# A change to a kernel

A Trainium2 kernel in Tile for eight cores. Each change is traced through the code before it is run; then its result is given, and at the end why.

## The inputs

From the reference program:

~~~python
kernel_name = 'mk_flamingo_gated_d1_seqx_r4_4e4fe0'
~~~

The reference program's inputs, by name, type and shape, before any split over the cores:

~~~text
x: bfloat16 [2, 1024, 256]
ctx_768: bfloat16 [2, 64, 192]
g_xattn: bfloat16 [1]
g_ffn: bfloat16 [1]
L0_xattn_g_x: bfloat16 [256]
L0_xattn_b_x: bfloat16 [256]
L0_xattn_g_c: bfloat16 [192]
L0_xattn_b_c: bfloat16 [192]
L0_xattn_Wq: bfloat16 [256, 1024]
L0_xattn_Wk: bfloat16 [192, 1024]
L0_xattn_Wv: bfloat16 [192, 1024]
L0_xattn_Wo: bfloat16 [1024, 256]
L0_ffn_router_w: bfloat16 [256, 8]
L0_ffn_router_b: bfloat16 [8]
L0_ffn_w1: bfloat16 [8, 256, 512]
L0_ffn_b1: bfloat16 [8, 512]
L0_ffn_w2: bfloat16 [8, 512, 256]
L0_ffn_b2: bfloat16 [8, 256]
L0_ffn_sw1: bfloat16 [2, 256, 512]
L0_ffn_sb1: bfloat16 [2, 512]
L0_ffn_sw2: bfloat16 [2, 512, 256]
L0_ffn_sb2: bfloat16 [2, 256]
~~~

## The kernel

This version passes the check below.

~~~python
import contextlib
import concourse.tile as tile
import concourse.bass as bass
from concourse import mybir
from concourse.libnrt import PhysicalAddress, get_dma_mask_from_physical, logical_to_physical_core_id
BF = mybir.dt.bfloat16
F32 = mybir.dt.float32
A = mybir.AluOpType
AF = mybir.ActivationFunctionType
AX = mybir.AxisListType
EPS = 1e-5
def input_shard_spec():
    return {
        "x": ("core_a", ("core_b", "hbm"), None),
        "ctx_768": ("core_a", None, None),
    }
def kernel(tc, ins, outs):
    nc = tc.nc
    out = outs[0]
    x_d, ctx_d = ins["x"], ins["ctx_768"]
    I = lambda n: ins["L0_xattn_" + n]
    Fi = lambda n: ins["L0_ffn_" + n]
    mm = nc.tensor.matmul
    V, S, G, T = nc.vector, nc.scalar, nc.gpsimd, nc.tensor
    SY = nc.sync
    with tc.sbuf_pool(name="sb", bufs=1) as sb:
        x_sb = sb.tile([128, 2, 256], BF, name="x_sb")
        SY.dma_start(out=x_sb[:], in_=x_d[0].rearrange("(p t) d -> p t d", t=2))
        c_sb = sb.tile([64, 192], BF, name="c_sb")
        S.dma_start(out=c_sb[:], in_=ctx_d[0])
        vx = sb.tile([128, 2, 2], F32, name="vx")
        vc = sb.tile([96, 2, 2], F32, name="vc")
        vcb = sb.tile([96, 2, 2], BF, name="vcb")
        for i in range(2):
            G.dma_start(out=vx[:, i, :], in_=I(("g_x", "b_x")[i])[:].rearrange("(p j) -> p j", j=2))
        wq = sb.tile([128, 2, 1024], BF, name="wq")
        SY.dma_start(out=wq[:], in_=I("Wq").rearrange("(p j) m -> p j m", j=2))
        for i in range(2):
            SY.dma_start(out=vcb[:, i, :], in_=I(("g_c", "b_c")[i])[:].rearrange("(p j) -> p j", j=2))
        wk = sb.tile([96, 2, 1024], BF, name="wk")
        SY.dma_start(out=wk[:], in_=I("Wk").rearrange("(p j) m -> p j m", j=2))
        tgr = sb.tile([128, 2], BF, name="tgr")
        SY.dma_start(out=tgr[:, 0:1], in_=ins["g_xattn"][:].unsqueeze(0).broadcast_to([128, 1]))
        SY.dma_start(out=tgr[:, 1:2], in_=ins["g_ffn"][:].unsqueeze(0).broadcast_to([128, 1]))
        wv = sb.tile([96, 2, 1024], BF, name="wv")
        SY.dma_start(out=wv[:], in_=I("Wv").rearrange("(p j) m -> p j m", j=2))
        wo = sb.tile([128, 8, 256], BF, name="wo")
        for hf in range(2):
            SY.dma_start(out=wo[64 * hf:64 * hf + 64],
                         in_=I("Wo")[512 * hf:512 * hf + 512].rearrange("(q p) d -> p q d", p=64))
        warm = sb.tile([128, 512], BF, name="warm")
        V.memset(warm[:], 0.0)
        epst = sb.tile([128, 2], F32, name="epst")
        V.memset(epst[:, 0:1], EPS * EPS)
        V.memset(epst[:, 1:2], EPS)
        idb = sb.tile([128, 128], BF, name="idb")
        V.memset(idb[:], 1.0)
        G.affine_select(out=idb[:], in_=idb[:], pattern=[[-1, 128]], compare_op=A.is_equal,
                        fill=0.0, base=0, channel_multiplier=1)
        mhalf = sb.tile([128, 2], F32, name="mhalf")
        G.memset(mhalf[:], -0.5)
        iota = sb.tile([128, 8], F32, name="iota")
        G.iota(iota[:], pattern=[[1, 8]], base=0, channel_multiplier=0, allow_small_or_imprecise_dtypes=True)
        blk = sb.tile([128, 128], BF, name="blk")
        V.memset(blk[:], 0.0)
        V.memset(blk[0:64, 0:64], 1.0)
        V.memset(blk[64:128, 64:128], 1.0)
        vB = sb.tile([128, 8, 128], BF, name="vB")
        V.memset(vB[:], 0.0)
        cT = sb.tile([10, 256], BF, name="cT")
        G.memset(cT[:], 1.0)
        every = sb.tile([128, 2, 7, 256], BF, name="every")
        V.memset(every[:, 0], 0.0)
        negm = sb.tile([128, 2, 2, 64], BF, name="negm")
        V.memset(negm[:], 0.0)
        sel0 = sb.tile([128, 8], BF, name="sel0")
        sel = sb.tile([128, 4, 2, 64], BF, name="sel")
        G.tensor_tensor(out=sel0[:], in0=idb[:, 0:8], in1=idb[:, 64:72], op=A.add)
        G.tensor_copy(out=sel[:], in_=sel0[:].rearrange("p (a b) -> p b a", a=2).unsqueeze(3).broadcast_to([128, 4, 2, 64]))
        G.memset(every[:, 1], 0.0)
        S.preload_act_table_set("natural_log_exp_and_others")
        rbb = sb.tile([128, 8], BF, name="rbb")
        SY.dma_start(out=rbb[:], in_=Fi("router_b")[:].unsqueeze(0).broadcast_to([128, 8]))
        rw = sb.tile([128, 2, 8], BF, name="rw")
        SY.dma_start(out=rw[:], in_=Fi("router_w").rearrange("(p j) e -> p j e", j=2))
        b1r = sb.tile([10, 512], BF, name="b1r")
        SY.dma_start(out=b1r[0:2, :], in_=Fi("sb1")[:])
        SY.dma_start(out=b1r[2:10, :], in_=Fi("b1")[:])
        w1s = sb.tile([128, 2, 2, 512], BF, name="w1s")
        SY.dma_start(out=w1s[:], in_=Fi("sw1").rearrange("e (p j) h -> p e j h", j=2))
        b2r = sb.tile([10, 256], BF, name="b2r")
        SY.dma_start(out=b2r[0:8, :], in_=Fi("b2")[:])
        SY.dma_start(out=b2r[8:10, :], in_=Fi("sb2")[:])
        w2s = sb.tile([128, 2, 4, 256], BF, name="w2s")
        SY.dma_start(out=w2s[:], in_=Fi("sw2").rearrange("e (k p) d -> p e k d", p=128))
        w1t, w2t = [], []
        for g in range(4):
            a = sb.tile([128, 2, 2, 512], BF, name=f"w1_{g}")
            b = sb.tile([128, 2, 4, 256], BF, name=f"w2_{g}")
            SY.dma_start(out=a[:], in_=Fi("w1")[2 * g:2 * g + 2].rearrange("e (p j) h -> p e j h", j=2))
            SY.dma_start(out=b[:], in_=Fi("w2")[2 * g:2 * g + 2].rearrange("e (k p) d -> p e k d", p=128))
            w1t.append(a)
            w2t.append(b)
        W1 = lambda e: w1s[:, e] if e < 2 else w1t[(e - 2) // 2][:, e % 2]
        W2 = lambda e: w2s[:, e] if e < 2 else w2t[(e - 2) // 2][:, e % 2]
        def stats(src, dst, nm):
            np_ = src.shape[0]
            st = sb.tile([np_, 6], F32, name=nm + "st")
            V.bn_stats(out=st[:], in_=src)
            V.bn_aggr(out=dst, in_=st[:])
        E = mybir.EngineType
        with tc.psum_pool(name="psA", bufs=1) as ps, contextlib.ExitStack() as order:
            def bank(nm, shape=(128, 512), dt=F32, tag="b", bufs=4):
                return ps.tile(list(shape), dt, name=nm, tag=tag, bufs=bufs)
            def small(nm, shape, dt):
                return ps.tile(list(shape), dt, name=nm, tag="tr", bufs=3)
            idle = bank("idle", tag="f", bufs=1)
            def fill(n, cols=128):
                for _ in range(n):
                    mm(idle[:, 0:cols], lhsT=warm[:, 0:128], rhs=warm[:, 0:cols], start=True, stop=True)
            def rstd(mv, scale, eps):
                ln = sb.tile(list(mv.shape), F32, name="ln")
                S.activation(out=ln[:], in_=mv, func=AF.Ln, scale=scale, bias=eps)
                S.activation(out=mv, in_=ln[:], func=AF.Exp, scale=-0.5)
            order.enter_context(tc.manual_schedule(engines={E.PE, E.DVE, E.Activation}))
            fill(8, 512)
            mvx = sb.tile([128, 2, 2], F32, name="mvx")
            mvc = sb.tile([64, 2], F32, name="mvc")
            xn = sb.tile([128, 2, 256], BF, name="xn")
            xnT = sb.tile([128, 2, 256], BF, name="xnT")
            cn = sb.tile([64, 192], BF, name="cn")
            cnT = sb.tile([96, 2, 64], BF, name="cnT")
            stx = sb.tile([128, 2, 6], F32, name="stx")
            def norm_x(t):
                V.tensor_scalar(out=xn[:, t, :], in0=x_sb[:, t, :], scalar1=mvx[:, t, 0:1], scalar2=mvx[:, t, 1:2],
                                op0=A.subtract, op1=A.mult)
            def turn_x(t):
                px = [small("px", [128, 128], BF) for j in range(2)]
                for j in range(2):
                    T.transpose(out=px[j][:], in_=xn[:, t, j::2], identity=idb[:])
                V.tensor_scalar(out=xnT[:, 0, t * 128:(t + 1) * 128], in0=px[0][:],
                                scalar1=vx[:, 0, 0:1], scalar2=vx[:, 1, 0:1], op0=A.mult, op1=A.add)
                S.activation(out=xnT[:, 1, t * 128:(t + 1) * 128], in_=px[1][:], func=AF.Identity,
                             bias=vx[:, 1, 1:2], scale=vx[:, 0, 1:2])
            G.tensor_copy(out=vc[:], in_=vcb[:])
            V.bn_stats(out=stx[:, 0, :], in_=x_sb[:, 0, :])
            V.bn_aggr(out=mvx[:, 0, :], in_=stx[:, 0, :])
            rstd(mvx[:, 0, 1:2], 1.0 + EPS, epst[:, 0:1])
            stats(c_sb[:], mvc[:], "c")
            rstd(mvc[:, 1:2], 1.0, epst[0:64, 1:2])
            V.bn_stats(out=stx[:, 1, :], in_=x_sb[:, 1, :])
            norm_x(0)
            V.bn_aggr(out=mvx[:, 1, :], in_=stx[:, 1, :])
            V.tensor_scalar(out=cn[:], in0=c_sb[:], scalar1=mvc[:, 0:1], scalar2=mvc[:, 1:2],
                            op0=A.subtract, op1=A.mult)
            turn_x(0)
            rstd(mvx[:, 1, 1:2], 1.0 + EPS, epst[:, 0:1])
            qT = sb.tile([128, 8, 256], BF, name="qT")
            kT = sb.tile([128, 8, 64], BF, name="kT")
            def queries(t, half, evac):
                pq = bank("pq", (128, 4, 128))
                for i in range(4):
                    m = half * 4 + i
                    for j in range(2):
                        mm(pq[:, i, :], lhsT=wq[:, j, m * 128:(m + 1) * 128], rhs=xnT[:, j, t * 128:(t + 1) * 128],
                           start=(j == 0), stop=(j == 1))
                for i in range(0, 4, 4 // len(evac)):
                    n = 4 // len(evac)
                    m = half * 4 + i
                    evac[i // n](out=qT[:, m:m + n, t * 128:(t + 1) * 128], in_=pq[:, i:i + n, :])
            def keys():
                pk = bank("pk", (128, 8, 64))
                for m in range(8):
                    for j in range(2):
                        mm(pk[:, m, :], lhsT=wk[:, j, m * 128:(m + 1) * 128], rhs=cnT[:, j, :],
                           start=(j == 0), stop=(j == 1))
                S.copy(out=kT[:], in_=pk[:])
            def values(hh, evac):
                pv = small("pv", [128, 512], F32)
                r = slice(64 * hh, 64 * hh + 64)
                for j in range(2):
                    mm(pv[r, :], lhsT=cnT[:, j, :], rhs=wv[:, j, hh * 512:(hh + 1) * 512], start=(j == 0),
                       stop=(j == 1), tile_position=(0, 64 * hh))
                return lambda: evac(out=vB[r, :, r], in_=pv[r, :].rearrange("p (a b) -> p a b", b=64))
            pc = small("pc", [96, 2, 64], BF)
            for j in range(2):
                T.transpose(out=pc[:, j, :], in_=cn[:, j::2], identity=idb[0:64, 0:64])
            for j in range(2):
                V.tensor_scalar(out=cnT[:, j, :], in0=pc[:, j, :], scalar1=vc[:, 0, j:j + 1],
                                scalar2=vc[:, 1, j:j + 1], op0=A.mult, op1=A.add)
            queries(0, 0, [S.copy])
            norm_x(1)
            queries(0, 1, [V.tensor_copy])
            keys()
            turn_x(1)
            nmT = sb.tile([128, 2, 128], BF, name="nmT")
            aT = sb.tile([128, 2, 2, 4, 128], BF, name="aT")
            oT = sb.tile([128, 2, 4, 256], BF, name="oT")
            oS = sb.tile([128, 2, 4, 2, 64], BF, name="oS")
            psm, pT, pd, po, ls, sS = {}, {}, {}, {}, {}, {}
            def scores(t, parities):
                for s in parities:
                    psm[t, s] = bank("psm", (128, 8, 64))
                for p in range(8):
                    for s in parities:
                        r = slice(64 * s, 64 * s + 64)
                        mm(psm[t, s][:, p, :], lhsT=qT[r, p, t * 128:(t + 1) * 128], rhs=kT[r, p, :],
                           start=True, stop=True, tile_position=(64 * s, 0))
            def row_max(t, s):
                V.tensor_reduce(out=negm[:, t, s, 0:8], in_=psm[t, s][:], axis=AX.X, op=A.max, negate=True)
            def turn_max(t, s, evac):
                pn = small("pn", [64, 128], BF)
                T.transpose(out=pn[:], in_=negm[:, t, s], identity=idb[:])
                evac(out=nmT[64 * s:64 * s + 64, t, :], in_=pn[:])
            def scores_T(t, s):
                pT[t, s] = bank("pT", (128, 4, 128))
                r = slice(64 * s, 64 * s + 64)
                for m in range(4):
                    for hf in range(2):
                        mm(pT[t, s][64 * hf:64 * hf + 64, m, :], lhsT=kT[r, hf * 4 + m, :],
                           rhs=qT[r, hf * 4 + m, t * 128:(t + 1) * 128], start=(m == 0), stop=False,
                           tile_position=(64 * s, 64 * hf), skip_group_check=True)
            def probs(t, s):
                for m in range(4):
                    mm(pT[t, s][:, m, :], lhsT=sel[64 * s:64 * s + 64, m].rearrange("p a b -> p (a b)"),
                       rhs=nmT[64 * s:64 * s + 64, t, :], start=False, stop=(m == 3), tile_position=(64 * s, 0),
                       skip_group_check=True)
            def exps(t, s):
                S.activation(out=aT[:, t, s], in_=pT[t, s][:], func=AF.Exp, scale=0.125)
            def sums(t, s):
                pd[t, s] = small("pd", [128, 4, 128], F32)
                mm(pd[t, s][:], lhsT=blk[:], rhs=aT[:, t, s], start=True, stop=True)
            def weigh(t, s):
                po[t, s] = bank("po", (128, 4, 128))
                for m in range(4):
                    mm(po[t, s][:, m, :], lhsT=vB[:, 2 * m + s, :], rhs=aT[:, t, s, m, :], start=True, stop=True)
            def weigh_rows(t):
                pd[t] = small("pd", [128, 2, 4, 2], F32)
                for s in range(2):
                    for m in range(4):
                        mm(pd[t][:, s, m, :], lhsT=aT[:, t, s, m, :], rhs=blk[:, ::64], start=True, stop=True)
                for s in range(2):
                    po[t, s] = small("po", [128, 4, 2, 64], F32)
                    for m in range(4):
                        mm(po[t, s][:, m], lhsT=aT[:, t, s, m, :], rhs=vB[:, 2 * m + s, :], start=True, stop=True)
                recs = sb.tile([128, 2, 4, 2], F32, name="recs")
                V.reciprocal(out=recs[:], in_=pd[t][:])
                for s in range(2):
                    V.tensor_tensor(out=oS[:, s], in0=po[t, s][:], in1=recs[:, s].unsqueeze(3).broadcast_to([128, 4, 2, 64]),
                                    op=A.mult)
            def turn_rows(t, s, evac):
                pt = small("pt", [128, 4, 128], BF)
                for m in range(4):
                    T.transpose(out=pt[:, m, :], in_=oS[:, s, m].rearrange("p a b -> p (a b)"), identity=idb[:])
                evac(out=oT[:, s, :, t * 128:(t + 1) * 128], in_=pt[:])
            def log_sums(t, s):
                ls[t, s] = sb.tile([128, 4, 128], F32, name=f"ls{t}{s}")
                S.activation(out=ls[t, s][:], in_=pd[t, s][:], func=AF.Ln)
            def take_sums(t, s):
                sS[t, s] = sb.tile([128, 4, 128], F32, name=f"sS{t}{s}")
                S.activation(out=sS[t, s][:], in_=ls[t, s][:], func=AF.Exp, scale=-1.0)
            def normalize(t, s):
                V.tensor_tensor(out=oT[:, s, :, t * 128:(t + 1) * 128], in0=po[t, s][:], in1=sS[t, s][:], op=A.mult)
            x2 = sb.tile([128, 2, 256], F32, name="x2")
            xfT = sb.tile([128, 2, 256], BF, name="xfT")
            mvf = sb.tile([128, 2, 2], F32, name="mvf")
            pw = {}
            def project(t, s):
                if s == 0:
                    pw[t] = bank("pw", (128, 256), tag="f", bufs=1) if t == 0 else small("pw", [128, 256], F32)
                for m in range(4):
                    mm(pw[t][:], lhsT=oT[:, s, m, t * 128:(t + 1) * 128], rhs=wo[:, 2 * m + s, :],
                       start=(s == 0 and m == 0), stop=(s == 1 and m == 3))
            def residual(t):
                V.scalar_tensor_tensor(out=x2[:, t, :], in0=pw[t][:], scalar=tg[:, 0:1], in1=x_sb[:, t, :],
                                       op0=A.mult, op1=A.add)
            def moments(t):
                stats(x2[:, t, :], mvf[:, t, :], f"f{t}")
                V.tensor_scalar(out=mvf[:, t, 1:2], in0=mvf[:, t, 1:2], scalar1=EPS, scalar2=None, op0=A.add)
                G.tensor_tensor(out=mvf[:, t, 1:2], in0=mvf[:, t, 1:2], in1=mhalf[:, 0:1], op=A.pow)
            xfs = {}
            def norm(t):
                xfs[t] = sb.tile([128, 256], BF, name=f"xf{t}")
                V.tensor_scalar(out=xfs[t][:], in0=x2[:, t, :], scalar1=mvf[:, t, 0:1], scalar2=mvf[:, t, 1:2],
                                op0=A.subtract, op1=A.mult)
            def turn_norm(t, evac):
                pf = small("pf", [128, 2, 128], BF)
                for j in range(2):
                    T.transpose(out=pf[:, j, :], in_=xfs[t][:, j::2], identity=idb[:])
                evac(out=xfT[:, :, t * 128:(t + 1) * 128], in_=pf[:])
            tg = sb.tile([128, 2], F32, name="tg")
            htg2 = sb.tile([128, 1], F32, name="htg2")
            gdum = sb.tile([128, 1], F32, name="gdum")
            b1T = sb.tile([128, 4, 10], F32, name="b1T")
            def tanh_gates():
                V.tensor_scalar(out=tg[:], in0=tg[:], scalar1=1.0, scalar2=None, op0=A.add)
                V.reciprocal(out=tg[:], in_=tg[:])
                V.tensor_scalar(out=tg[:], in0=tg[:], scalar1=-2.0, scalar2=1.0, op0=A.mult, op1=A.add)
                V.tensor_scalar(out=htg2[:], in0=tg[:, 1:2], scalar1=0.5, scalar2=None, op0=A.mult)
            scores(0, (0, 1))
            row_max(0, 0)
            row_max(0, 1)
            values(0, S.copy)()
            scores_T(0, 0)
            turn_max(0, 0, S.copy)
            take_v = values(1, V.tensor_copy)
            turn_max(0, 1, V.tensor_copy)
            V.tensor_scalar(out=tg[:], in0=tgr[:], scalar1=40.0, scalar2=None, op0=A.min)
            S.activation(out=tg[:], in_=tg[:], func=AF.Exp, scale=2.0)
            take_v()
            probs(0, 0)
            exps(0, 0)
            scores_T(0, 1)
            probs(0, 1)
            exps(0, 1)
            tanh_gates()
            sums(0, 0)
            log_sums(0, 0)
            fill(3)
            sums(0, 1)
            log_sums(0, 1)
            take_sums(0, 0)
            queries(1, 0, [V.tensor_copy])
            weigh(0, 0)
            take_sums(0, 1)
            normalize(0, 0)
            weigh(0, 1)
            queries(1, 1, [S.copy])
            pbt = small("pbt", [128, 4, 10], BF)
            for k in range(4):
                T.transpose(out=pbt[:, k, :], in_=b1r[0:10, k * 128:(k + 1) * 128], identity=idb[0:10, 0:10])
            normalize(0, 1)
            V.tensor_copy(out=b1T[:], in_=pbt[:])
            project(0, 0)
            scores(1, (0, 1))
            row_max(1, 0)
            project(0, 1)
            scores_T(1, 0)
            turn_max(1, 0, S.copy)
            residual(0)
            stats(x2[:, 0, :], mvf[:, 0, :], "f0")
            rstd(mvf[:, 0, 1:2], 1.0, epst[:, 1:2])
            row_max(1, 1)
            probs(1, 0)
            exps(1, 0)
            norm(0)
            scores_T(1, 1)
            turn_max(1, 1, S.copy)
            turn_norm(0, V.tensor_copy)
            acc = sb.tile([128, 2, 256], F32, name="acc")
            outb = sb.tile([128, 2, 256], BF, name="outb")
            comb = sb.tile([128, 2, 8], F32, name="comb")
            with tc.sbuf_pool(name="hb", bufs=6) as hb:
                hs = {}
                def gelu(e, h, ph, ks):
                    for i, k in enumerate(ks):
                        S.activation(out=h[:, k, :], in_=ph[:, i, :], func=AF.Gelu, bias=b1T[:, k, e:e + 1])
                def up(e, t=None, later=False):
                    n = 256 if t is None else 128
                    rhs = xfT[:] if t is None else xfT[:, :, t * 128:(t + 1) * 128]
                    hs[e, t] = h = hb.tile([128, 4, n], BF, name="h", tag="h")
                    per = 512 // n
                    for q in range(4 // per):
                        ph = bank("ph", (128, per, n))
                        for i in range(per):
                            k = q * per + i
                            for j in range(2):
                                mm(ph[:, i, :], lhsT=W1(e)[:, j, k * 128:(k + 1) * 128], rhs=rhs[:, j, :],
                                   start=(j == 0), stop=(j == 1))
                        if later:
                            return lambda: gelu(e, h, ph, range(per))
                        gelu(e, h, ph, range(q * per, q * per + per))
                cbs, rt = {}, {}
                def router(t):
                    pr = small("prt", [128, 8], F32)
                    for j in range(2):
                        mm(pr[:], lhsT=xfT[:, j, t * 128:(t + 1) * 128], rhs=rw[:, j, :], start=(j == 0), stop=(j == 1))
                    gt = sb.tile([128, 8], F32, name=f"gt{t}")
                    V.tensor_tensor(out=gt[:], in0=pr[:], in1=rbb[:], op=A.add)
                    mx = sb.tile([128, 8], F32, name=f"mx{t}")
                    V.max(out=mx[:], in_=gt[:])
                    ix = sb.tile([128, 8], mybir.dt.uint32, name=f"ix{t}")
                    V.max_index(out=ix[:], in_max=mx[:], in_values=gt[:])
                    ixf = sb.tile([128, 2], F32, name=f"ixf{t}")
                    V.tensor_copy(out=ixf[:], in_=ix[:, 0:2])
                    rt[t] = mx, ixf, sb.tile([128, 4], F32, name=f"pe{t}")
                    V.tensor_scalar(out=rt[t][2][:, 0:1], in0=mx[:, 0:1], scalar1=mx[:, 1:2], scalar2=None, op0=A.subtract)
                def weights(t):
                    mx, ixf, pe = rt[t]
                    S.activation(out=pe[:, 1:2], in_=pe[:, 0:1], func=AF.Tanh, scale=0.5)
                    V.tensor_scalar(out=pe[:, 2:3], in0=pe[:, 1:2], scalar1=0.5, scalar2=0.5, op0=A.mult, op1=A.add)
                    V.tensor_scalar(out=pe[:, 3:4], in0=pe[:, 1:2], scalar1=-0.5, scalar2=0.5, op0=A.mult, op1=A.add)
                    o1 = sb.tile([128, 8], F32, name=f"o1{t}")
                    V.tensor_scalar(out=o1[:], in0=iota[:], scalar1=ixf[:, 0:1], scalar2=pe[:, 2:3], op0=A.is_equal, op1=A.mult)
                    o2 = sb.tile([128, 8], F32, name=f"o2{t}")
                    V.tensor_scalar(out=o2[:], in0=iota[:], scalar1=ixf[:, 1:2], scalar2=pe[:, 3:4], op0=A.is_equal, op1=A.mult)
                    V.tensor_tensor(out=o1[:], in0=o1[:], in1=o2[:], op=A.add)
                    V.tensor_scalar(out=comb[:, t, :], in0=o1[:], scalar1=tg[:, 1:2], scalar2=None, op0=A.mult)
                    cbs[t] = cb = sb.tile([128, 8], BF, name=f"cb{t}")
                    V.tensor_scalar(out=cb[:], in0=o1[:], scalar1=2.0, scalar2=None, op0=A.mult)
                def turn_comb(t):
                    pct = small("pct", [8, 128], BF)
                    T.transpose(out=pct[:], in_=cbs[t][:], identity=idb[:])
                    V.tensor_copy(out=cT[0:8, t * 128:(t + 1) * 128], in_=pct[:])
                def shared(t):
                    mm(ysh[:, t, :], lhsT=cT[:, t * 128:(t + 1) * 128], rhs=b2r[:], start=False, stop=True,
                       skip_group_check=True)
                    V.scalar_tensor_tensor(out=acc[:, t, :], in0=ysh[:, t, :], scalar=htg2[:, 0:1], in1=acc[:, t, :],
                                           op0=A.mult, op1=A.add)
                ysh = bank("ysh", (128, 2, 256), tag="f", bufs=1)
                def down(e, to=None):
                    y = ysh if e < 2 else small("y", [128, 2, 256], F32)
                    ts = range(2) if to is None else [to]
                    for t in ts:
                        h = hs[e, to]
                        c0 = t * 128 if to is None else 0
                        for k in range(4):
                            mm(y[:, t, :], lhsT=h[:, k, c0:c0 + 128], rhs=W2(e)[:, k, :],
                               start=(k == 0 and (e > 1 or (e == 0 and t == 0))), stop=(k == 3 and e > 1), skip_group_check=True)
                    for t in ts:
                        if e > 1:
                            dst = outb if e == 9 else acc
                            V.scalar_tensor_tensor(out=dst[:, t, :], in0=y[:, t, :], scalar=comb[:, t, e - 2:e - 1],
                                                   in1=(x2 if e == 2 else acc)[:, t, :], op0=A.mult, op1=A.add)
                first = up(0, 0, later=True)
                router(0)
                probs(1, 1)
                exps(1, 1)
                S.activation(out=gdum[:], in_=aT[:, 1, 1, 3, 127:128], func=AF.Gelu)
                first()
                up(1, 0)
                weigh_rows(1)
                up(2, 0)
                turn_rows(1, 0, V.tensor_copy)
                down(0, 0)
                turn_rows(1, 1, V.tensor_copy)
                up(3, 0)
                weights(0)
                down(1, 0)
                project(1, 0)
                project(1, 1)
                residual(1)
                moments(1)
                norm(1)
                work = [(e, 0) for e in range(2, 6)] + [(e, 1) for e in range(6)] + [(6, None), (7, None)] \
                    + [(e, t) for t in range(2) for e in (8, 9)]
                for i, w in enumerate(work):
                    if i + 2 < len(work):
                        up(*work[i + 2])
                    down(*w)
                    if w == (3, 0):
                        turn_norm(1, V.tensor_copy)
                    if w == (4, 0):
                        turn_comb(0)
                        router(1)
                    if w == (5, 0):
                        shared(0)
                    if w == (0, 1):
                        weights(1)
                    if w == (2, 1):
                        turn_comb(1)
                    if w == (3, 1):
                        shared(1)
                order.close()
        out_r = out[:, :, :].flatten().rearrange("(r p t d) -> t p r d", r=8, p=128, t=2)
        with tc.collective(replica_groups=[list(range(8))], shared_outs=[every[:]], sems=2) as cc:
            for arm in tc.SwitchCoreId([mybir.EngineType.Pool], n=128):
                rank = arm.logical % 8
                first = arm.logical - rank
                dst = logical_to_physical_core_id(first)
                pa = PhysicalAddress.from_phys(dst)
                if rank:
                    mask = get_dma_mask_from_physical(arm.pa.phys, dst)
                    for t in range(2):
                        cc.remote_dma(every[:, t, rank - 1, :], outb[:, t, :], remote_sem=cc.sems[t],
                                      pid=pa.pnc, routing_id=pa.rid, dma_engine_mask=mask)
                else:
                    cc.wait_entry_barrier(synchronizes=[every[:]])
                    for t in range(2):
                        inc = sum(get_dma_mask_from_physical(logical_to_physical_core_id(first + r), dst).bit_count()
                                  for r in range(1, 8))
                        cc.wait_inc(cc.sems[t], inc, acquire=[every[:, t]])
        for t in range(2):
            nc.scalar.dma_start(out=out_r[t, :, 0, :], in_=outb[:, t, :])
            nc.sync.dma_start(out=out_r[t, :, 1:8, :], in_=every[:, t])
~~~

## The check

Each version is built for the chip and then run in the instruction-level simulator with its race detector on. The run must end, and the outputs must be finite and agree with the reference within bounds. A version can fail by a data race, a semaphore race, a deadlock, NaN or inf, wrong values, a read of memory that it has not written, or a refusal by the build. The simulator fills memory that was never written with NaN and refuses most reads of bytes that still belong to an earlier tile. Tile gives a tile its slot at its first write; tiles of one tag take their slots in the order in which the code first writes them, while other ready work may be reordered; a deadlock over slots is found when the kernel is built.

## Change 1, to the kernel above

~~~diff
--- before.py
+++ after.py
@@ -114,10 +114,10 @@
                 return ps.tile(list(shape), dt, name=nm, tag=tag, bufs=bufs)
             def small(nm, shape, dt):
                 return ps.tile(list(shape), dt, name=nm, tag="tr", bufs=3)
-            idle = bank("idle", tag="f", bufs=1)
+            idle = [bank("idle", tag="f", bufs=1)]
             def fill(n, cols=128):
                 for _ in range(n):
-                    mm(idle[:, 0:cols], lhsT=warm[:, 0:128], rhs=warm[:, 0:cols], start=True, stop=True)
+                    mm(idle[-1][:, 0:cols], lhsT=warm[:, 0:128], rhs=warm[:, 0:cols], start=True, stop=True)
             def rstd(mv, scale, eps):
                 ln = sb.tile(list(mv.shape), F32, name="ln")
                 S.activation(out=ln[:], in_=mv, func=AF.Ln, scale=scale, bias=eps)
@@ -332,9 +332,9 @@
             normalize(0, 1)
             V.tensor_copy(out=b1T[:], in_=pbt[:])
             project(0, 0)
+            project(0, 1)
             scores(1, (0, 1))
             row_max(1, 0)
-            project(0, 1)
             scores_T(1, 0)
             turn_max(1, 0, S.copy)
             residual(0)
@@ -345,8 +345,13 @@
             exps(1, 0)
             norm(0)
             scores_T(1, 1)
+            idle.append(bank("idle2", tag="f", bufs=1))
+            fill(5)
             turn_max(1, 1, S.copy)
+            fill(5)
             turn_norm(0, V.tensor_copy)
+            probs(1, 1)
+            exps(1, 1)
             acc = sb.tile([128, 2, 256], F32, name="acc")
             outb = sb.tile([128, 2, 256], BF, name="outb")
             comb = sb.tile([128, 2, 8], F32, name="comb")
@@ -385,9 +390,11 @@
                     V.tensor_copy(out=ixf[:], in_=ix[:, 0:2])
                     rt[t] = mx, ixf, sb.tile([128, 4], F32, name=f"pe{t}")
                     V.tensor_scalar(out=rt[t][2][:, 0:1], in0=mx[:, 0:1], scalar1=mx[:, 1:2], scalar2=None, op0=A.subtract)
+                def squash(t):
+                    pe = rt[t][2]
+                    S.activation(out=pe[:, 1:2], in_=pe[:, 0:1], func=AF.Tanh, scale=0.5)
                 def weights(t):
                     mx, ixf, pe = rt[t]
-                    S.activation(out=pe[:, 1:2], in_=pe[:, 0:1], func=AF.Tanh, scale=0.5)
                     V.tensor_scalar(out=pe[:, 2:3], in0=pe[:, 1:2], scalar1=0.5, scalar2=0.5, op0=A.mult, op1=A.add)
                     V.tensor_scalar(out=pe[:, 3:4], in0=pe[:, 1:2], scalar1=-0.5, scalar2=0.5, op0=A.mult, op1=A.add)
                     o1 = sb.tile([128, 8], F32, name=f"o1{t}")
@@ -422,11 +429,10 @@
                             dst = outb if e == 9 else acc
                             V.scalar_tensor_tensor(out=dst[:, t, :], in0=y[:, t, :], scalar=comb[:, t, e - 2:e - 1],
                                                    in1=(x2 if e == 2 else acc)[:, t, :], op0=A.mult, op1=A.add)
+                S.activation(out=gdum[:], in_=aT[:, 1, 1, 3, 127:128], func=AF.Gelu)
                 first = up(0, 0, later=True)
                 router(0)
-                probs(1, 1)
-                exps(1, 1)
-                S.activation(out=gdum[:], in_=aT[:, 1, 1, 3, 127:128], func=AF.Gelu)
+                squash(0)
                 first()
                 up(1, 0)
                 weigh_rows(1)
@@ -456,6 +462,7 @@
                     if w == (5, 0):
                         shared(0)
                     if w == (0, 1):
+                        squash(1)
                         weights(1)
                     if w == (2, 1):
                         turn_comb(1)
~~~

### Trace

1. The diff, in order.
- `idle` becomes a one-element list; `fill` writes `idle[-1]` (PSUM tag "f", one slot).
- `project(0, 1)` moves ahead of `scores(1, (0, 1))`; it touches `pw[0]` (tag "f"), `oT` and `wo`.
- `idle2` is a new tile of tag "f"; two `fill(5)` calls write its columns 0:128.
- `probs(1, 1)` and `exps(1, 1)` move up, behind `turn_norm(0, ...)`; they touch `pT[1,1]` (tag "b"), `sel`, `nmT` and `aT`.
- `squash` takes the Tanh line out of `weights`.
- The `gdum` Gelu moves ahead of `up(0, 0, later=True)`; `squash(0)` stands behind `router(0)`.
- `squash(1)` stands directly before `weights(1)`.

2. The list. `fill(8, 512)` and `fill(3)` run in Python before the append, so `idle[-1]` is the first tile there. Both later `fill(5)` calls come after `idle.append(bank("idle2", tag="f", bufs=1))` and hit `idle2`. The shape is (128, 512) F32, 2048 bytes, one bank. Each matmul has K=128, M=128, N=128 with bf16 operands and an fp32 output. `warm` was set by `V.memset(warm[:], 0.0)`. Nothing reads `idle2`, so its unwritten columns 128:512 cannot surface as NaN.

3. Tag "f" has one slot. First writes in code order are `idle` (fill 8), `pw[0]` (`project(0, 0)`, m=0), `idle2` (first `fill(5)`), and `ysh` (`down(0, 0)`). Does any earlier tile get touched after its successor begins? The last write of `idle` is `fill(3)`, before `project(0, 0)`. The last access of `pw[0]` is `residual(0)`, traced before the append. The last access of `idle2` is the second `fill(5)`, before `down(0, 0)`. The lifetimes are disjoint in program order, and the slot handover carries the release of the earlier tile.

4. Can that handover hang TensorE under the manual order? The first fill waits for `residual(0)` on VectorE. VectorE reaches it after `normalize(0, 1)`, the `b1T` copy and `row_max(1, 0)`. `row_max(1, 0)` needs `psm[1,0]` from `scores(1, ...)`, which TensorE has issued before the fill. `residual(0)` itself needs `project(0, 0)` and `project(0, 1)`, also earlier on TensorE, plus `tg` from `tanh_gates()` much earlier. Every producer precedes the waiting fill, so no cycle forms here.

5. `project(0, 1)` now precedes `scores(1, ...)`. It reads `oT[:, 1, m, 0:128]`, written by `normalize(0, 1)`, which stands above `project(0, 0)`. `normalize(0, 1)` needs `po[0,1]` from `weigh(0, 1)` and `sS[0,1]` from `take_sums(0, 1)`, both earlier. The accumulation in `pw[0]` is 8 matmuls: start at s=0, m=0, stop at s=1, m=3. They are now contiguous, so no other start enters that bank between them.

6. Tag "b", four slots, around the move: `pq(1,0)`, `po00`, `po01`, `pq(1,1)`, `psm10`, `psm11`, `pT10`, `pT11`, then `ph`. `project` for t=0 allocates none of these, so the sequence is unaltered. `psm10` and `psm11` need released slots: `pq(1,0)` is freed by its VectorE copy and `po00` by `normalize(0, 0)`. `pT10` and `pT11` can use those of `po01` and `pq(1,1)`, freed by `normalize(0, 1)` and a ScalarE copy. All those readers come earlier.

7. `probs(1, 1)` moved up. Its inputs are `nmT[64:128, 1, :]`, written by the ScalarE copy of `turn_max(1, 1, S.copy)`, and `negm[:, 1, 1]` from `row_max(1, 1)` behind that. Both calls stand above it. `pT[1,1]` was opened by `scores_T(1, 1)`: m=0 starts for each half of 64 partitions, m=1..3 come without a start. The m=0 start clears the bank's bits in its two quadrants, and later columns overwrite, then `probs` adds. Could the ten fills, each `start=True`, clear those bits? The Trainium skill's PSUM page limits the clearing to the bank that holds the output; `idle2` is live with `pT[1,1]` and sits in its own slot and bank. The sums survive.

8. `exps(1, 1)` follows `turn_max`'s copy and `exps(1, 0)` on ScalarE. TensorE reaches `probs(1, 1)` after the `turn_norm(0)` transposes, which need `norm(0)` on VectorE. That needs `rstd(mvf[:, 0, 1:2], ...)`, a ScalarE Ln/Exp pair placed before `exps(1, 0)`. No ScalarE instruction ahead of those waits on `probs(1, 1)`. Releasing `pT[1,1]` earlier only loosens tag "b": `ph` of `up(0, 0)` can take a `psm` slot, freed by a `row_max`.

9. Tag "tr", three slots: `pn(1,0)`, `pn(1,1)`, `pf`, `prt`, `pd[1]`, `po`, `po`. `probs` and `fill` use no slot of this tag. `prt` takes the slot freed by the `pn(1,0)` copy, and `pd[1]` that of `pn(1,1)`; `po` tiles take `pf` and `prt`, read by VectorE before the `recs` reciprocal. The order holds.

10. ScalarE now runs `exps(1, 1)`, `gdum`, `squash(0)`, `first()`. `gdum` reads `aT[:, 1, 1, 3, 127:128]`, written just before by `exps(1, 1)`. `squash(0)` reads `pe[:, 0:1]`, which `router(0)` writes on VectorE; `rt[0]` exists because `router(0)` ran first in Python. The router matmuls need `xfT` columns 0:128, copied in `turn_norm(0)`. `router(0)` waits on no Gelu, since `first()` only evacuates `ph`. TensorE may wait at `up` for banks, but `router(0)` stands ahead of `up(1, 0)`, so the chain runs.

11. Does `weights` still find its Tanh? `weights(0)` comes after `squash(0)`, with `up(3, 0)` between; `weights(1)` comes right after `squash(1)` at (0, 1). `router(1)` ran at (4, 0), which is earlier in `work`. In both, `pe[:, 1:2]` is written before the 0.5 and -0.5 lines read it. `pe` in `weights` is still unpacked from `rt[t]`, and o1/o2 read columns 2 and 3.

12. `ysh` after `idle2`: the fills set bits on columns 0:128. `down(0, 0)` starts with k=0, e=0, t=0, which clears the whole bank by the page in step 7; `down(0, 1)` without start then overwrites columns 256:512 at first touch. The fills' zeros cannot enter the result in any case, and stale bits are gone.

13. Weighing: all moved reads have their writers above them, and slot waits point backwards only. The riskiest new access is the first `fill(5)` into the slot of `pw[0]`, closed by `residual(0)` standing before it with all its producers earlier. The forecast is a pass.

Verdict before the run: it passes the check (chance of passing: 93 in 100).

### Result

The version passed the check.

## Why change 1 passed

A near version deadlocked:

~~~text
concourse.bass_interp.DeadlockException: Deadlock detected!
Tile pw_410 (needed by I-411, InstMatmult from kernel.py::272) is waiting for a slot of tag 'f' of pool 'psA' (bufs=1); all of that tag's slots are held by idle_183.
If the tiles on a line above must be live at the same time, raise bufs= for their tag or give some of them another tag.
Core 0, ins I-412, InstMatmult from kernel.py::272 deadlocked waiting for instruction I-411, InstMatmult from kernel.py::272 to start in instruction I-412
Core 0, ins I-413, InstMatmult from kernel.py::272 deadlocked waiting for instruction I-412, InstMatmult from kernel.py::272 to start in instruction I-413
[cut]
~~~

From that version to this one:

~~~diff
--- before.py
+++ after.py
@@ -115,8 +115,8 @@
             def small(nm, shape, dt):
                 return ps.tile(list(shape), dt, name=nm, tag="tr", bufs=3)
-            idle = bank("idle", tag="f", bufs=1)
+            idle = [bank("idle", tag="f", bufs=1)]
             def fill(n, cols=128):
                 for _ in range(n):
-                    mm(idle[:, 0:cols], lhsT=warm[:, 0:128], rhs=warm[:, 0:cols], start=True, stop=True)
+                    mm(idle[-1][:, 0:cols], lhsT=warm[:, 0:128], rhs=warm[:, 0:cols], start=True, stop=True)
             def rstd(mv, scale, eps):
                 ln = sb.tile(list(mv.shape), F32, name="ln")
@@ -346,4 +346,5 @@
             norm(0)
             scores_T(1, 1)
+            idle.append(bank("idle2", tag="f", bufs=1))
             fill(5)
             turn_max(1, 1, S.copy)
~~~

The place that could most easily have broken is tag "f" of pool psA, with `bufs=1`. Its tiles are first written in the order `idle`, `pw[0]`, `idle2`, `ysh`. The new `fill(5)` calls stand after `residual(0)`, the last read of `pw[0]`. Because `idle.append(bank("idle2", tag="f", bufs=1))` comes first, `idle[-1]` is a new tile there, and the last write of `idle` stays at `fill(3)`, before `project(0, 0)`. Each tile's accesses therefore end before the next begins.

The near version has neither the list nor the append, so its late `fill(5)` calls still write the old `idle`. Its slot cannot be released before those fills. They stand later on the manually ordered TensorE stream than `project(0, 0)`, whose first matmul needs the slot. The message says this: `pw_410`, needed by I-411, waits for tag 'f' while `idle_183` holds all its slots, and I-412 and I-413 queue behind. I-411 is likely the first matmul of `project(0, 0)`. The rule comes from the message together with the code: with one slot, and both on a manually ordered stream, a tile's last access must precede the next tile's first write.

On a chip. No chip run of this version is shown, and a pass in the simulator leaves that open.

The trace in hindsight. The forecast was right. Step 3 decided it by listing the four tiles of tag "f" and the last access of the first three, and step 2 supplied that `idle[-1]` is the old tile for `fill(8, 512)` and `fill(3)` and `idle2` for both later calls. Step 4 closed the order of the slot wait through `residual(0)`. The recount of the tag "b" and tag "tr" sequences, the 8 matmuls of `pw[0]` and the `ysh` start flag agrees with the code. The pass settles, for the simulator, the doubts about slot cycles and about clearing bits in `pT[1,1]`. No step rested on left-out lines.

To carry over. When writes to a scratch tile are added later in a kernel, check whether another tile of the same single-slot tag is first written in between. If so, on a manually ordered engine, give the late writes a fresh tile, first written after that other tile's last read, or raise `bufs=` for the tag or give some of the tiles another tag.
